# A change to a kernel

A Trainium2 kernel in raw Bass. Each change is traced through the code before it is run; then its result is given, and at the end why.

## The inputs

From the reference program:

~~~python
kernel_name = 'mk_decoder_postln_d1_seqx_r8_e9cbe8'
~~~

The reference program's inputs, by name, type and shape:

~~~text
x: float32 [8, 128, 128]
ctx_1024: float32 [8, 128, 128]
L0_attn_qkv_w: float32 [384, 128]
L0_attn_qkv_b: float32 [384]
L0_attn_proj_w: float32 [128, 128]
L0_attn_proj_b: float32 [128]
L0_attn_rel_emb: float32 [16, 199, 8]
L0_xattn_wq: float32 [128, 128]
L0_xattn_wk: float32 [128, 128]
L0_xattn_wv: float32 [128, 128]
L0_xattn_wo: float32 [128, 128]
L0_ffn_router_w: float32 [64, 128]
L0_ffn_correction_bias: float32 [64]
L0_ffn_up_w: float32 [64, 128, 64]
L0_ffn_down_w: float32 [64, 64, 128]
L0_ffn_shared_up_w: float32 [128, 256]
L0_ffn_shared_down_w: float32 [256, 128]
~~~

## The kernel

This version passes the check below. Parts that the changes do not touch are left out, as marked.

~~~python
from contextlib import ExitStack
import concourse.bass as bass
from concourse import mybir
F32 = mybir.dt.float32
BF16 = mybir.dt.bfloat16
F16 = mybir.dt.float16
F32R = mybir.dt.float32r
ALU = mybir.AluOpType
ACT = mybir.ActivationFunctionType
AX = mybir.AxisListType
NB, L, D = 8, 128, 128
H, HD = 16, 8
NG, GH = 4, 4
MAX_REL = 100
NREL = 2 * MAX_REL - 1
REL0 = L - MAX_REL
NEG = 1.0e8
CAUSAL = -1.0e30
SCALE = float(HD) ** -0.5
EPS = 1e-5
TINY = 1e-18
E, TOPK, EG, TOPG = 64, 8, 8, 4
ES = E // EG
IM = 64
NPAIR = E // 2
NSH = 2
ROUTE_SCALE = 2.5
HB = 4
HT = HB * L
NV = HD + 1
NU = NB * NG
STAGES = 2 * NU
LT = 2
LV = LT + 1
MOE0 = STAGES + 1
CH = NPAIR + NSH
ROOTS, ROOT_RING = 2, 5
ROOT_SETS = NPAIR // ROOTS
EARLY = 2 * ROOTS
LD = 4
STEPS = MOE0 + 2 * CH + LD
R = LD + 1
PARTS = 14
GATHERED, BACK, TURN, PROJ, LOG, TOKENS, USE = 7, 8, 9, 10, 11, 12, 13
BATCHES = [(range(0, 2), 1.25), (range(2, 4), 2.5), (range(4, 6), 1.2), (range(6, 8), 1.2)]
ROUTE0 = [NG * (NB + seqs[-1]) + USE + 1 for seqs, _ in BATCHES]
ROUTE0[3] += 3
def part_step(q, part):
    return ROUTE0[q] + int(min(part, PARTS - 2) / BATCHES[q][1]) + (part == PARTS - 1)
ROOTS_AT = [part_step(q, PARTS - 1) for q in range(len(BATCHES))]
CT = [ROOTS_AT[1] + 1, ROOTS_AT[3] + 1]
def at_step(s, offset):
    B, rest = divmod(s - offset, NG)
    return B if rest == 0 and 0 <= B < 2 * NB else None
def issued(s, offset):
    return max(0, min((s - offset) // NG + 1, 2 * NB))
REPS = 4
ROWS = REPS * HD
RING = 3
REST2 = 2 * NB
BS, BX, BP, BO, BM, BN = (1, 4, 0), 2, 3, 5, 6, 7
BH = (0, 1, 3, 4)
PREP_BANKS = [0, 1, 2, 3, 4, 6, 7]
TASKS = (["w_self", "x0", "x1", "q0", "q1", "rel", "k0", "k1", "v0", "v1", "w_cross", "ctx0", "ctx1",
          "vc0", "vc1", "w_router"]
         + [f"bias{n}" for n in range(L // 4)]
         + ["kc0", "kc1"])
def by_vector(task):
    if task.startswith("bias"):
        i = 4 * int(task[4:])
        return i < REL0 or i >= MAX_REL
    return task in ("w_self", "rel", "v0", "v1")
def out_count(task, vector):
    return sum(by_vector(t) == vector for t in TASKS[:TASKS.index(task) + 1])
def piece(n):
    size = 2 * E * IM // NB
    return n // (NB // 2), slice(n % (NB // 2) * size, (n % (NB // 2) + 1) * size)
def h_bank(k):
    return (0, 1)[k % 2] if k < NSH + EARLY else BH[k % len(BH)]
def early_bank(c):
    return (3, 4)[c % 2]
def loads_of(n):
    return n // ROOT_RING + 1 - (n % ROOT_RING < EARLY // ROOTS)
def units_before(sets):
    f, m = sets // ROOT_SETS, sets % ROOT_SETS
    return f * CH + (NSH + m * ROOTS if m else 0)
def probs_by_vector(U):
    return U % 4 != 3 if U < NU else U % 4 == 0
def head_of(g, h4):
    return 4 * h4 + g
def probs_copied(U):
    v = probs_by_vector(U)
    return v, sum(probs_by_vector(n) == v for n in range(U + 1))
def decoder_layer(nc, x, ctx_in, qkv_w, qkv_b, proj_w, proj_b, rel_emb, wq, wk, wv, wo,
                  router_w, corr, up_w, down_w, sh_up, sh_down, out):
    with ExitStack() as ctx:
        def sb(name, shape, dt=F32):
            return ctx.enter_context(nc.sbuf_tensor(name, shape, dt))
        def sem(name):
            return ctx.enter_context(nc.semaphore(name))
        ps = [ctx.enter_context(nc.psum_tensor(f"bank{n}", [128, 512], F32)) for n in range(8)]
        with ExitStack() as first:
            def sb1(name, shape, dt=F32):
                return first.enter_context(nc.sbuf_tensor(name, shape, dt))
# ... lines 105 to 113 left out
        x2_hi = sb("x2_hi", [128, NB * L], F32R)
# ... lines 115 to 117 left out
        with ExitStack() as second:
            def sb2(name, shape, dt=F32):
                return second.enter_context(nc.sbuf_tensor(name, shape, dt))
# ... lines 121 to 136 left out
        ident = sb("ident", [128, 128])
# ... lines 138 to 156 left out
        wc_t = sb("wc_t", [128, 4, D])
        rw_t = sb("rw_t", [128, E])
        rel_t = sb("rel_t", [128, 2 * L])
        x_t = sb("x_t", [128, NB * L])
        q_t = sb("q_t", [128, NB * L])
# ... lines 162 to 168 left out
        q_dram, qc_dram = (nc.dram_tensor(f"{n}_dram", (2, D, NB * L), F32, kind="Internal").ap() for n in ("q", "qc"))
        k_dram, kc_dram = (nc.dram_tensor(f"{n}_dram", (REPS, D, NB * L), F32, kind="Internal").ap() for n in ("k", "kc"))
# ... lines 171 to 182 left out
        x2_t = x_t
        r_exp = sb("r_exp", [128, HB, E])
# ... lines 185 to 203 left out
        root = sb("root", [128, HB, E])
        root_t = q_lo[0:E, :]
        tiny_col = sb("tiny_col", [128, 1])
        root_dram = nc.dram_tensor("root_dram", (E, NB * L), F32, kind="Internal").ap()
# ... lines 208 to 245 left out
        xt_ready = sem("xt_ready")
# ... lines 247 to 252 left out
        roots_kept = sem("roots_kept")
# ... lines 254 to 267 left out
        on_ready = sem("on_ready")
        mom_ready = sem("mom_ready")
# ... lines 270 to 280 left out
        exp_done = sem("exp_done")
        pt_out_a = sem("pt_out_a")
        ot_out = sem("ot_out")
        ont_out = sem("ont_out")
        rstd_ready = sem("rstd_ready")
        xt_out = sem("xt_out")
        qc_out = sem("qc_out")
        logit_exp = sem("logit_exp")
        ct_out = sem("ct_out")
# ... lines 290 to 294 left out
        def bank_of(task):
            return ps[PREP_BANKS[TASKS.index(task) % len(PREP_BANKS)]]
        @block.sync
        def _(sp):
# ... lines 299 to 316 left out
            sp.dma_start(shared[:, 1, :].rearrange("p (c d) -> p c d", c=NSH),
                         sh_down.rearrange("(c i) d -> i c d", c=NSH)).then_inc(ld["sdn"], 16)
            def keep(store, parts, what, cols, kept):
                for part in parts:
                    sp.dma_start(store[part, :, cols], what[:, cols]).then_inc(kept, 16)
            def gather(B):
                b, r = B % NB, B % RING
                cols = slice(b * L, (b + 1) * L)
                if B >= RING:
                    sp.wait_ge(scores_ready, NG * (B - RING + 1))
                queries, keys = (q_dram, k_dram) if B < NB else (qc_dram, kc_dram)
                for rep in range(2):
# ... lines 329 to 335 left out
            def load_piece(n):
                if n >= 2:
                    sp.wait_ge(w_split, n - 1)
                way, cols = piece(n)
                if way == 0:
                    sp.dma_start(incoming[:, n % 2, :].rearrange("p (e i) -> p e i", i=IM),
                                 up_w[cols.start // IM:cols.stop // IM].rearrange("e d i -> d e i"))\
                        .then_inc(ld[f"piece{n % 2}"], 16)
                else:
                    sp.dma_start(incoming[:, n % 2, :].rearrange("p (c d) -> p c d", d=D),
                                 down_w.rearrange("(c e) i d -> (e i) c d", e=2)[:, cols.start // D:cols.stop // D])\
                        .then_inc(ld[f"piece{n % 2}"], 16)
# ... lines 348 to 365 left out
            for B in range(RING, 2 * NB):
# ... lines 367 to 375 left out
                    keep(kc_dram, (2, 3), kc_t, every, kc_kept)
                if 0 <= B - 7 < NB:
                    b = B - 7
                    cols = slice(b * L, (b + 1) * L)
                    sp.wait_ge(qc_split, 2 * (b + 1))
                    keep(qc_dram, (0,), q_hi, cols, qc_kept[b % 2])
                    keep(qc_dram, (1,), q_lo, cols, qc_kept[b % 2])
                if 2 <= B - 7 < NB:
                    load_piece(B - 7)
            for f in range(2):
                cols = slice(f * HT, (f + 1) * HT)
                sp.wait_ge(ct_out, f + 1)
                if f == 0:
                    sp.wait_ge(w_split, NB)
                    sp.wait_ge(pv_done, STAGES)
                sp.dma_start(root_dram[:, cols], root_t[:, cols]).then_inc(roots_kept, 16)
                sp.wait_ge(roots_kept, 16 * (f + 1))
                for m in range(ROOT_SETS):
                    n = f * ROOT_SETS + m
                    if n < EARLY // ROOTS:
                        continue
                    if n >= ROOT_RING:
                        sp.wait_ge(scaled_ready, units_before(n - ROOT_RING + 1))
                    some = root_dram[2 * ROOTS * m:2 * ROOTS * (m + 1), cols].rearrange("(c e) t -> e c t", e=2)
                    for e in range(2):
                        sp.dma_start(roots[e * IM:(e + 1) * IM, n % ROOT_RING], some[e].partition_broadcast(IM))\
                            .then_inc(roots_here[n % ROOT_RING], 16)
            for f in range(2):
# ... lines 404 to 408 left out
        def _(pool):
            chain = [0]
            def link(ins):
                chain[0] += 1
                ins.then_inc(pool_chain, 1)
                pool.wait_ge(pool_chain, chain[0])
            link(nc.gpsimd.memset(ident[:, :], 0.0))
            nc.gpsimd.affine_select(out=ident[:, :], in_=ident[:, :], compare_op=ALU.not_equal, fill=1.0,
                                    base=0, pattern=[[-1, 128]], channel_multiplier=1).then_inc(ident_made, 1)
            pool.wait_ge(ident_made, 1)
            nc.gpsimd.tensor_copy(identb[:, :], ident[:, :]).then_inc(pads_made, 1)
            nc.gpsimd.memset(tiny_col[:, :], TINY).then_inc(pads_made, 1)
            nc.gpsimd.memset(rel_t[:, :], 0.0).then_inc(pads_made, 1)
# ... lines 422 to 437 left out
            pool.wait_ge(q_high, 1)
            nc.gpsimd.tensor_tensor(q_lo[:, :].bitcast(F32R), q_t[:, :], q_hi[:, :], ALU.subtract).then_inc(q_split, 1)
            pool.wait_ge(k_high, 1)
            nc.gpsimd.tensor_tensor(k_t[:, :].bitcast(F32R), k_t[:, :], k_hi[:, :], ALU.subtract).then_inc(k_split, 1)
# ... lines 442 to 448 left out
            nc.gpsimd.memset(k_bd2[:, :, :, :].bitcast(F32), 0.0).then_inc(zeroed, 1)
            pool.wait_ge(out_a, sum(not by_vector(t) for t in TASKS))
            pool.wait_ge(k_kept, 16 * REPS)
            nc.gpsimd.tensor_copy(k_hi[:, :].bitcast(F32R), kc_t[:, :]).then_inc(k_split, 1)
            pool.wait_ge(k_split, 2)
            nc.gpsimd.tensor_tensor(kc_t[:, :].bitcast(F32R), kc_t[:, :], k_hi[:, :], ALU.subtract).then_inc(k_split, 1)
            for B in range(2 * NB):
                if 0 <= B - 5 < NB:
                    b = B - 5
                    cols = slice(b * L, (b + 1) * L)
                    pool.wait_ge(qc_out, b + 1)
                    if b == 0:
                        pool.wait_ge(q_kept, 16 * 2)
                    nc.gpsimd.tensor_copy(q_hi[:, cols].bitcast(F32R), q_t[:, cols]).then_inc(qc_split, 1)
                    pool.wait_ge(qc_split, 2 * b + 1)
                    nc.gpsimd.tensor_tensor(q_lo[:, cols].bitcast(F32R), q_t[:, cols], q_hi[:, cols], ALU.subtract)\
                        .then_inc(qc_split, 1)
                if B >= NB:
# ... lines 467 to 476 left out
                    pool.wait_ge(ld[f"piece{b % 2}"], 16 * (b // 2 + 1))
                    nc.gpsimd.tensor_copy(w_hi[:, way, cols], incoming[:, b % 2]).then_inc(w_high, 1)
                    pool.wait_ge(w_high, b + 1)
                    nc.gpsimd.tensor_tensor(w_lo[:, way, cols], incoming[:, b % 2], w_hi[:, way, cols],
                                            ALU.subtract).then_inc(w_split, 1)
            for k in range(-1, 2 * CH):
                if k in (-1, REST2):
                    for b in range(0 if k < 0 else HB, HB if k < 0 else NB):
                        cols = slice(b * L, (b + 1) * L)
                        pool.wait_ge(xt_out, NB + b + 1)
                        nc.gpsimd.tensor_tensor(x2_lo[:, cols], x2_t[:, cols], x2_hi[:, cols],
                                                ALU.subtract).then_inc(x2_split, 1)
# ... lines 489 to 495 left out
        def _(pe):
            def start(task):
                n = TASKS.index(task)
                if n >= len(PREP_BANKS):
                    before = TASKS[n - len(PREP_BANKS)]
                    v = by_vector(before)
                    pe.wait_ge(out_v if v else out_a, out_count(before, v))
            def transposes(task, blocks, rows=128):
                start(task)
                for n, src in enumerate(blocks):
                    cols = src.shape[0]
                    last = nc.tensor.transpose(bank_of(task)[:, n * 128:n * 128 + cols], src, ident[0:cols, 0:cols])
                last.then_inc(task_done, 1)
            def project(task, w, src, half):
                start(task)
                nc.tensor.matmul(bank_of(task)[:, :], w, src[:, half * HT:(half + 1) * HT],
                                 start=True, stop=True).then_inc(task_done, 1)
            def values(task, w, src, half):
                start(task)
                for n in range(HB):
                    b = half * HB + n
                    last = nc.tensor.matmul(bank_of(task)[:, n * D:(n + 1) * D], src[:, b * L:(b + 1) * L], w,
                                            start=True, stop=True)
                last.then_inc(task_done, 1)
# ... lines 520 to 527 left out
            pe.wait_ge(bias_ordered, 1)
            nc.tensor.transpose(ps[5][:, 0:2], qkvb_perm[:, :], ident[0:2, 0:2]).then_inc(bias_col, 1)
            pe.wait_ge(out_v, out_count("w_self", True))
            pe.wait_ge(out_a, out_count("x0", False))
            project("q0", w_t[:, 0, :], x_t, 0)
# ... lines 533 to 550 left out
            transposes("w_router", [rw_raw[:, :]])
            pe.wait_ge(out_v, out_count("rel", True))
            for n in range(L // 4):
                start(f"bias{n}")
# ... lines 555 to 564 left out
            pe.wait_ge(out_v, sum(by_vector(t) for t in TASKS))
            pe.wait_ge(out_a, sum(not by_vector(t) for t in TASKS) - 2)
            pe.wait_ge(bank_zero, 1)
            pe.wait_ge(consts_made, 1)
            pe.wait_ge(pads_made, 4)
            def product(bank, w, act, first, last):
                for n, (a, b) in enumerate(((0, 0), (1, 0), (0, 1))):
                    ins = nc.tensor.matmul(bank, w[a], act[b], start=(first and n == 0), stop=(last and n == 2),
                                           skip_group_check=True)
                return ins
            def scores(U):
                B, g = U // NG, U % NG
                b, r, bank = B % NB, B % RING, ps[BS[U % 3]]
                if U == 2:
                    pe.wait_ge(out_a, sum(not by_vector(t) for t in TASKS))
                if U >= 3:
                    pe.wait_ge(exp_done, U - 2)
                if g == 0:
                    pe.wait_ge(stack_here[r], 16 * (2 + GH) * (B // RING + 1))
# ... lines 584 to 588 left out
                else:
                    nc.tensor.matmul(bank[:, :].rearrange("p (h j) -> p h j", h=GH), identb[:, :],
                                     causal[:, :].unsqueeze(1).broadcast_to([128, GH, L]), start=True, stop=False,
                                     skip_group_check=True)
                nc.tensor.matmul(bank[:, :], q_stk[r][:, g, :], k_bd[r][:, g].rearrange("p h j -> p (h j)"),
                                 start=False, stop=True, skip_group_check=True).then_inc(scores_ready, 1)
            def wait_probs(U):
                v, n = probs_copied(U)
                pe.wait_ge(pt_out_v if v else pt_out_a, n)
            def transpose_probs(U):
                pe.wait_ge(exp_done, U + 1)
                if U >= 1:
                    wait_probs(U - 1)
                for h4 in range(GH):
                    last = nc.tensor.transpose(ps[BP][:, h4 * L:(h4 + 1) * L],
                                               probs[:, U % 3, h4 * L:(h4 + 1) * L], ident[:, :])
                last.then_inc(probst_ready, 1)
            def values_of(U):
                B, g = U // NG, U % NG
                wait_probs(U)
                if g == 0 and B >= 1:
                    pe.wait_ge(ot_out, B)
                for h4 in range(GH):
                    last = nc.tensor.matmul(ps[BO][32 * h4:32 * h4 + NV, g * L:(g + 1) * L],
                                            v_aug[:, B // NB, B % NB, head_of(g, h4), :],
                                            probs_t[:, U % 3, h4 * L:(h4 + 1) * L], start=True, stop=True)
                last.then_inc(pv_done, 1)
            def back(B):
                pe.wait_ge(ot_out, B + 1)
                if B >= 1:
                    pe.wait_ge(on_ready, B)
                for g in range(NG):
                    last = nc.tensor.transpose(ps[BM][:, g * 128:(g + 1) * 128], o_t[:, B % 2, g * 128:(g + 1) * 128],
                                               ident[:, :])
                last.then_inc(back_ready, 1)
            def turn_outputs(B):
                pe.wait_ge(on_ready, B + 1)
                if B >= 1:
                    pe.wait_ge(xt_out, B)
                if NG * B + TURN > CT[0]:
                    pe.wait_ge(ct_out, 1)
                nc.tensor.transpose(ps[BN][:, 0:128], o_norm[:, B % 2, :], ident[:, :]).then_inc(ont_ready, 1)
            def read_tokens(B):
                pe.wait_ge(qc_out, B + 1) if B < NB else pe.wait_ge(logit_exp, B - NB + 1)
            def output_projection(B):
                pe.wait_ge(ont_out, B + 1)
                if B >= 1:
                    pe.wait_ge(mom_ready, B)
                if B >= 1:
                    read_tokens(B - 1)
                w = w_t[:, 3, :] if B < NB else wc_t[:, 3, :]
                nc.tensor.matmul(ps[BX][:, 0:D], on_t[:, B % 2, :], w, start=True, stop=True)\
                    .then_inc(proj_ready, 1)
            def turn_tokens(B):
                pe.wait_ge(x_norm, B + 1)
                src = (x1_tok if B < NB else x2_tok)[:, B % NB, :]
                pe.wait_ge(ont_out, B + 1)
                if NG * B + TOKENS > CT[0]:
                    pe.wait_ge(ct_out, 1)
                nc.tensor.transpose(ps[BN][:, 0:D], src, ident[:, :]).then_inc(xt_ready, 1)
            def use_tokens(B):
                b = B % NB
                pe.wait_ge(xt_out, B + 1)
                pe.wait_ge(mom_ready, B + 1)
                if B < NB:
                    nc.tensor.matmul(ps[BX][:, 0:L], wc_t[:, 0, :], x1_t[:, b % 2, :], start=True, stop=True)\
                        .then_inc(q_ready, 1)
                else:
                    nc.tensor.matmul(ps[BX][:, 0:E], x2_t[:, b * L:(b + 1) * L], rw_t[:, :],
                                     start=True, stop=True).then_inc(logit_ready, 1)
            def turn_weights(f):
                pe.wait_ge(root_ready, 2 * (f + 1))
                pe.wait_ge(ont_out, issued(CT[f], TURN))
                pe.wait_ge(xt_out, issued(CT[f], TOKENS))
                for n in range(HB):
                    last = nc.tensor.transpose(ps[BN][0:E, n * L:(n + 1) * L], root[:, n, :], ident[:, :])
                last.then_inc(ct_ready, 1)
            def expert_up(k):
                f, c = k // CH, k % CH - NSH
                if k < 2:
                    pe.wait_ge(exp_done, STAGES - 1 + k)
                elif k < NSH + EARLY + 2:
                    pe.wait_ge(scaled_ready, k - 1)
                else:
                    pe.wait_ge(scaled_ready, k - len(BH) + 1)
                if c == -NSH:
                    pe.wait_ge(x2_split, (f + 1) * HB)
                if k == 0:
                    pe.wait_ge(w_split, 1)
                if k == NSH:
                    pe.wait_ge(w_split, NB)
                if c >= 0:
                    w = [t[:, 0, c * 128:(c + 1) * 128] for t in (w_hi, w_lo)]
                else:
                    w = [t[:, 0, (c + NSH) * 128:(c + NSH + 1) * 128] for t in (sh_hi, sh_lo)]
                product(ps[h_bank(k)][:, :], w, [t[:, f * HT:(f + 1) * HT] for t in (x2_hi, x2_lo)],
                        True, True).then_inc(h_ready, 1)
            def spread_root(c):
                if c == 0:
                    wait_probs(STAGES - 1)
                    pe.wait_ge(ct_out, 1)
                    pe.wait_ge(consts_made, 5)
                if c >= 2:
                    pe.wait_ge(root_copied, c - 1)
                nc.tensor.matmul(ps[early_bank(c)][:, :],
                                 pick[:, c, :], root_t[:, 0:HT], start=True, stop=True).then_inc(root_spread, 1)
            def expert_down(k):
                f, c = k // CH, k % CH - NSH
# ... lines 697 to 699 left out
                if k == CH:
                    pe.wait_ge(ct_out, 2)
                if c >= 0:
                    w = [t[:, 1, c * 128:(c + 1) * 128] for t in (w_hi, w_lo)]
                else:
                    w = [t[:, 1, (c + NSH) * 128:(c + NSH + 1) * 128] for t in (sh_hi, sh_lo)]
                product(ps[(BO, BN)[f]][:, :], w, (unit_hi[:, k % R], unit_lo[:, k % R]), c == -NSH,
                        c == NPAIR - 1).then_inc(down_done, 1)
            def turn_y(f):
                pe.wait_ge(y_out_t, f + 1)
                if f == 0:
                    pe.wait_ge(on_ready, 2 * NB)
                else:
                    pe.wait_ge(ymom_ready, 1)
                for n in range(HB):
                    last = nc.tensor.transpose(ps[BM][:, n * D:(n + 1) * D], y_t[:, n * L:(n + 1) * L], ident[:, :])
                last.then_inc(yback_ready, 1)
            for s in range(STEPS):
                k = s - MOE0
                if s < STAGES:
                    scores(s)
                if 0 <= k < 2 * CH:
                    expert_up(k)
                if at_step(s, BACK) is not None:
                    back(at_step(s, BACK))
                if at_step(s, PROJ) is not None:
                    output_projection(at_step(s, PROJ))
                if at_step(s, USE) is not None:
                    use_tokens(at_step(s, USE))
                if 0 <= s - LT < STAGES:
                    transpose_probs(s - LT)
                if at_step(s, TURN) is not None:
                    turn_outputs(at_step(s, TURN))
                if at_step(s, TOKENS) is not None:
                    turn_tokens(at_step(s, TOKENS))
                if 0 <= s - LV < STAGES and (s - LV) % 2 == 1:
                    values_of(s - LV - 1)
                    values_of(s - LV)
                if s in CT:
                    turn_weights(CT.index(s))
                if 0 <= k + 1 - NSH < EARLY:
                    spread_root(k + 1 - NSH)
                if k == CH + LD + 2:
                    turn_y(0)
                if LD <= k:
                    expert_down(k - LD)
            turn_y(1)
        @block.scalar
        def _(act):
            chain = [0]
            def link(ins):
                chain[0] += 1
                ins.then_inc(a_chain, 1)
                act.wait_ge(a_chain, chain[0])
            act.preload_act_table_set("natural_log_exp_and_others")
            def done(task):
                act.wait_ge(task_done, TASKS.index(task) + 1)
                return bank_of(task)[:, :]
            act.wait_ge(ident_made, 1)
            for keys in (k_bd0, k_bd1):
                nc.scalar.mul(keys[:, :, :, :].rearrange("p g h j -> p (g h) j"),
                              ident[:, :].unsqueeze(1).broadcast_to([128, NG * GH, L]), 0.0).then_inc(zeroed, 1)
            nc.scalar.copy(x_t[:, 0:HT], done("x0")).then_inc(out_a, 1)
            nc.scalar.copy(x_t[:, HT:], done("x1")).then_inc(out_a, 1)
            act.wait_ge(bias_col, 1)
            link(nc.scalar.copy(qkvb_col[:, :], ps[5][:, 0:2]))
            nc.scalar.activation(q_t[:, 0:HT], done("q0"), ACT.Identity, bias=qkvb_col[:, 0:1]).then_inc(out_a, 1)
            nc.scalar.activation(q_t[:, HT:], done("q1"), ACT.Identity, bias=qkvb_col[:, 0:1]).then_inc(out_a, 1)
            link(nc.scalar.mul(kb_col[:, :], qkvb_col[:, 1:2], SCALE))
            for f in range(2):
                nc.scalar.activation(k_t[:, f * HT:(f + 1) * HT], done(f"k{f}"), ACT.Identity, bias=kb_col[:, :],
                                     scale=SCALE).then_inc(out_a, 1)
            for c in range(2):
                nc.scalar.copy(wc_t[:, c, :].rearrange("p (d h) -> p h d", h=H),
                               done("w_cross")[:, c * D:(c + 1) * D].rearrange("p (h d) -> p h d", h=H))
            nc.scalar.copy(wc_t[:, 2:4, :].rearrange("p c d -> p (c d)"), done("w_cross")[:, 2 * D:4 * D])\
                .then_inc(out_a, 1)
            nc.scalar.copy(ctx_t[:, 0:HT], done("ctx0")).then_inc(out_a, 1)
            nc.scalar.copy(ctx_t[:, HT:], done("ctx1")).then_inc(out_a, 1)
            for f in range(2):
                nc.scalar.copy(v_aug[:, 1, f * HB:(f + 1) * HB, :, 0:HD].rearrange("p b h d -> p (b h) d"),
                               done(f"vc{f}").rearrange("p (n d) -> p n d", d=HD)).then_inc(out_a, 1)
            nc.scalar.copy(rw_t[:, :], done("w_router")[:, 0:E]).then_inc(out_a, 1)
            act.wait_ge(out_a, out_count("k1", False))
            nc.scalar.copy(q_hi[:, :].bitcast(F32R), q_t[:, :]).then_inc(q_high, 1)
            nc.scalar.copy(k_hi[:, :].bitcast(F32R), k_t[:, :]).then_inc(k_high, 1)
            for n in range(L // 4):
                if not by_vector(f"bias{n}"):
                    nc.scalar.copy(pos[:, :, 4 * n:4 * n + 4],
                                   done(f"bias{n}").rearrange("p (i r) -> p r i", i=4)).then_inc(out_a, 1)
            act.wait_ge(k_kept, 16 * REPS)
            nc.scalar.mul(kc_t[:, 0:HT], done("kc0"), SCALE).then_inc(out_a, 1)
            nc.scalar.mul(kc_t[:, HT:], done("kc1"), SCALE).then_inc(out_a, 1)
            act.wait_ge(consts_made, 4)
            def exps(U):
                act.wait_ge(max_ready, U + 1)
                if U >= 3:
                    act.wait_ge(probst_ready, U - 2)
                for h4 in range(GH):
                    last = nc.scalar.activation(probs[:, U % 3, h4 * L:(h4 + 1) * L],
                                                ps[BS[U % 3]][:, h4 * L:(h4 + 1) * L], ACT.Exp,
                                                bias=neg_max[:, U % 4, h4:h4 + 1])
                last.then_inc(exp_done, 1)
            def probs_out(U):
                act.wait_ge(probst_ready, U + 1)
                if U >= 3:
                    act.wait_ge(pv_done, U - 2)
                nc.scalar.copy(probs_t[:, U % 3, :], ps[BP][:, :]).then_inc(pt_out_a, 1)
            def outputs_out(B):
                act.wait_ge(pv_done, NG * (B + 1))
                if B >= 2:
                    act.wait_ge(back_ready, B - 1)
                nc.scalar.copy(o_t[:, B % 2, :], ps[BO][:, :]).then_inc(ot_out, 1)
            def turned_out(B):
                act.wait_ge(ont_ready, B + 1)
                if B >= 2:
                    act.wait_ge(proj_ready, B - 1)
                nc.scalar.copy(on_t[:, B % 2, :], ps[BN][:, 0:128]).then_inc(ont_out, 1)
            def log_variance(B):
                act.wait_ge(mom_ready, B + 1)
                chain[0] += 1
                nc.scalar.activation(ln_var[:, B % 2], moments[:, B % 2, 1:2], ACT.Ln, bias=eps_col[:, :])\
                    .then_inc(a_chain, 1)
            def deviation(B):
                act.wait_ge(a_chain, chain[0])
                nc.scalar.activation(rstd[:, B % 2], ln_var[:, B % 2], ACT.Exp, scale=-0.5).then_inc(rstd_ready, 1)
            def tokens_out(B):
                act.wait_ge(xt_ready, B + 1)
                b = B % NB
                if 2 <= B < NB:
                    act.wait_ge(q_ready, B - 1)
                if B == NB:
                    act.wait_ge(task_done, len(TASKS))
                dst = x1_t[:, b % 2, :] if B < NB else x2_t[:, b * L:(b + 1) * L]
                if B >= NB:
                    nc.scalar.copy(x2_hi[:, b * L:(b + 1) * L], ps[BN][:, 0:D])
                nc.scalar.copy(dst, ps[BN][:, 0:D]).then_inc(xt_out, 1)
            def queries_out(B):
                b = B % NB
                if B < NB:
                    act.wait_ge(q_ready, b + 1)
                    if b == 0:
                        act.wait_ge(q_split, 1)
                    nc.scalar.copy(q_t[:, b * L:(b + 1) * L], ps[BX][:, 0:L]).then_inc(qc_out, 1)
                else:
                    act.wait_ge(logit_ready, b + 1)
                    if b in (HB, HB + 2):
                        act.wait_ge(exp_read, (b - HB) // 2 + 1)
                    nc.scalar.activation(r_exp[:, b % HB, :], ps[BX][:, 0:E], ACT.Exp, scale=-1.0)\
                        .then_inc(logit_exp, 1)
            def weights_out(f):
                act.wait_ge(ct_ready, f + 1)
                if f == 0:
                    for n in range(2):
                        act.wait_ge(qc_kept[n], 16 * 2 * (NB // 2))
                nc.scalar.copy(root_t[:, f * HT:(f + 1) * HT], ps[BN][0:E, :]).then_inc(ct_out, 1)
            def first_roots(q):
                seqs = BATCHES[q][0]
                at = slice(seqs[0] % HB, seqs[0] % HB + len(seqs))
                act.wait_ge(comb_ready, q + 1)
                link(nc.scalar.activation(comb_ln[:, at, :], comb[:, at, :], ACT.Ln, bias=tiny_col[:, :]))
                nc.scalar.activation(root0[:, at, :], comb_ln[:, at, :], ACT.Exp, scale=0.5)
                nc.scalar.activation(root_inv[:, at, :], comb_ln[:, at, :], ACT.Exp, scale=-0.5).then_inc(root_newton, 1)
            def root_out(c):
                if c == 0:
                    act.wait_ge(w_split, NB)
                act.wait_ge(root_spread, c + 1)
                nc.scalar.copy(roots[:, c // ROOTS, c % ROOTS], ps[early_bank(c)][:, :]).then_inc(root_copied, 1)
            def squares(k):
                act.wait_ge(scaled_ready, k + 1)
                if k >= 3:
                    act.wait_ge(lo_ready, k - 2)
                if k >= R:
                    act.wait_ge(down_done, k - R + 1)
                nc.scalar.activation(unit[:, k % 3], scaled[:, k % 3], ACT.Square)
                nc.scalar.activation(unit_hi[:, k % R], scaled[:, k % 3], ACT.Square).then_inc(hi_ready, 1)
            def y_copy(f):
                act.wait_ge(down_done, (f + 1) * CH)
                if f == 1:
                    act.wait_ge(yback_ready, 1)
                nc.scalar.copy(y_t[:, :], ps[(BO, BN)[f]][:, :]).then_inc(y_out_t, 1)
            def y_deviation(f):
                act.wait_ge(ymom_ready, f + 1)
                link(nc.scalar.activation(y_ln[:, :], y_mom[:, :, 1], ACT.Ln, bias=eps_col[:, :]))
                nc.scalar.activation(y_rstd[:, :], y_ln[:, :], ACT.Exp, scale=-0.5).then_inc(yrstd_ready, 1)
            for s in range(STEPS):
                k = s - MOE0
                if at_step(s, LOG) is not None:
                    log_variance(at_step(s, LOG))
                if at_step(s, GATHERED) is not None:
                    outputs_out(at_step(s, GATHERED))
                if s in ROOTS_AT:
                    first_roots(ROOTS_AT.index(s))
                if s - 1 in CT:
                    weights_out(CT.index(s - 1))
                if 0 <= s - LT < STAGES and not probs_by_vector(s - LT):
                    probs_out(s - LT)
                if at_step(s, TURN) is not None:
                    turned_out(at_step(s, TURN))
                if at_step(s, LOG) is not None:
                    deviation(at_step(s, LOG))
                if at_step(s, TOKENS) is not None:
                    tokens_out(at_step(s, TOKENS))
                if at_step(s, USE) is not None:
                    queries_out(at_step(s, USE))
                if s < STAGES:
                    exps(s)
                if 0 <= k < 2 * CH:
                    squares(k)
                if 0 <= k + 1 - NSH < EARLY:
                    root_out(k + 1 - NSH)
                if k == CH + LD:
                    y_copy(0)
                if k == CH + LD + 5:
                    y_deviation(0)
            y_copy(1)
            y_deviation(1)
        @block.vector
        def _(dve):
            chain = [0]
            def link(ins):
                chain[0] += 1
                ins.then_inc(v_chain, 1)
                dve.wait_ge(v_chain, chain[0])
            def mark(ins):
                chain[0] += 1
                ins.then_inc(v_chain, 1)
            def settle():
                if chain[0]:
                    dve.wait_ge(v_chain, chain[0])
            def done(task):
                dve.wait_ge(task_done, TASKS.index(task) + 1)
                return bank_of(task)[:, :]
            nc.vector.memset(ps[BO][:, :], 0.0).then_inc(bank_zero, 1)
            dve.wait_ge(ident_made, 1)
            nc.vector.tensor_reduce(head_mask[:, :], ident[:, :].rearrange("p (d h) -> p h d", h=H), AX.X, ALU.add).then_inc(heads_made, 1)
            dve.wait_ge(ld["qkvb"], 16)
            nc.vector.tensor_copy(qkvb_perm[:, :].rearrange("p (d h) -> p h d", h=H),
# ... lines 938 to 954 left out
            def spread_queries(c):
                if c >= 2:
                    dve.wait_ge(task_done, TASKS.index(f"bias{8 * (c - 1) - 1}") + 1)
                src = q_t[:, 32 * NB * c:32 * NB * (c + 1)].rearrange("p (i b) -> p i b", b=NB)
                for h in range(H):
                    last = nc.vector.tensor_scalar(q_spread[:, c % 2, :, h * NB:(h + 1) * NB], src,
                                                   head_mask[:, h:h + 1], None, ALU.mult)
                last.then_inc(spread_ready, 1)
            def values_out(half):
                nc.vector.tensor_tensor(v_aug[:, 0, half * HB:(half + 1) * HB, :, 0:HD],
                                        done(f"v{half}").rearrange("p (b h d) -> p b h d", b=HB, h=H),
                                        vb_row[:, :].rearrange("p (h d) -> p h d", h=H).unsqueeze(1)
                                        .broadcast_to([128, HB, H, HD]), ALU.add).then_inc(out_v, 1)
            def bias_out(n):
                nc.vector.tensor_tensor(pos[:, :, 4 * n:4 * n + 4], done(f"bias{n}").rearrange("p (i r) -> p r i", i=4),
                                        rel_mask[:, 4 * n:4 * n + 4].unsqueeze(1).broadcast_to([128, H * NB, 4]),
                                        ALU.add).then_inc(out_v, 1)
# ... lines 972 to 988 left out
            def maxima(U):
                dve.wait_ge(scores_ready, U + 1)
                if U >= 4:
                    dve.wait_ge(exp_done, U - 3)
                nc.vector.tensor_reduce(neg_max[:, U % 4, :], ps[BS[U % 3]][:, :].rearrange("p (h j) -> p h j", h=GH),
                                        AX.X, ALU.max, negate=True).then_inc(max_ready, 1)
            def probs_out(U):
                dve.wait_ge(probst_ready, U + 1)
                if U >= 3:
                    dve.wait_ge(pv_done, U - 2)
                nc.vector.tensor_copy(probs_t[:, U % 3, :], ps[BP][:, :]).then_inc(pt_out_v, 1)
            def normalise(B):
                dve.wait_ge(back_ready, B + 1)
                if B >= 2:
                    dve.wait_ge(ont_ready, B - 1)
                o = ps[BM][:, :].rearrange("p (h c) -> p h c", h=H)
                link(nc.vector.reciprocal(rden[:, B % 2, :], o[:, :, HD]))
                nc.vector.tensor_tensor(o_norm[:, B % 2, :].rearrange("p (h g d) -> p g h d", h=GH, g=NG),
                                        o[:, :, 0:HD].rearrange("p (g h) d -> p g h d", g=NG),
                                        rden[:, B % 2, :].rearrange("p (g h) -> p g h", g=NG).unsqueeze(3)
                                        .broadcast_to([128, NG, GH, HD]), ALU.mult).then_inc(on_ready, 1)
            def residual(B):
                dve.wait_ge(proj_ready, B + 1)
                if B == 0:
                    dve.wait_ge(xb_made, 1)
                base = (x_tok if B < NB else x1_tok)[:, B % NB, :]
                link(nc.vector.tensor_tensor(res[:, B % 2, :], ps[BX][:, 0:D], base, ALU.add))
                link(nc.vector.bn_stats(stats[:, B % 2, :], res[:, B % 2, :]))
                nc.vector.bn_aggr(moments[:, B % 2, :], stats[:, B % 2, :]).then_inc(mom_ready, 1)
            def layer_norm(B):
                dve.wait_ge(rstd_ready, B + 1)
                dst = (x1_tok if B < NB else x2_tok)[:, B % NB, :]
                nc.vector.tensor_scalar(dst, res[:, B % 2, :], moments[:, B % 2, 0:1], rstd[:, B % 2, :],
                                        ALU.subtract, ALU.mult).then_inc(x_norm, 1)
            def route(q, part):
# ... lines 1024 to 1027 left out
                if part == 0:
                    dve.wait_ge(logit_exp, seqs[-1] + 1)
                    dve.wait_ge(ld["corr"], 16)
                    nc.vector.tensor_scalar(r_one[:, all_n, :], r_exp[:, all_n, :], 1.0, None, ALU.add)\
# ... lines 1032 to 1097 left out
            def units(k):
                f, c = k // CH, k % CH - NSH
                dve.wait_ge(h_ready, k + 1)
                if k >= 3:
                    dve.wait_ge(hi_ready, k - 2)
                h = ps[h_bank(k)][:, :]
                if c >= 0:
                    n = f * ROOT_SETS + c // ROOTS
                    if n < EARLY // ROOTS:
                        dve.wait_ge(root_copied, c + 1)
                    else:
                        dve.wait_ge(roots_here[n % ROOT_RING], 32 * loads_of(n))
                    ins = nc.vector.scalar_tensor_tensor(scaled[:, k % 3], h, 0.0, roots[:, n % ROOT_RING, c % ROOTS],
                                                         ALU.max, ALU.mult)
                else:
                    ins = nc.vector.tensor_scalar(scaled[:, k % 3], h, 0.0, None, ALU.max)
                ins.then_inc(scaled_ready, 1)
            def y_residual(f, part):
                if part == 1:
# ... lines 1117 to 1121 left out
                    last.then_inc(ymom_ready, 1)
                    return
                dve.wait_ge(yback_ready, f + 1)
                if f:
                    dve.wait_ge(yrstd_ready, 1)
                link(nc.vector.tensor_tensor(y_res[:, :, :].rearrange("p n d -> p (n d)"), ps[BM][:, :],
                                             x2_tok[:, f * HB:(f + 1) * HB, :].rearrange("p n d -> p (n d)"), ALU.add))
            def y_norm(f):
                dve.wait_ge(yrstd_ready, f + 1)
                for n in range(HB):
                    last = nc.vector.tensor_scalar(y_out[:, f * HB + n, :], y_res[:, n, :], y_mom[:, n, 0:1],
                                                   y_rstd[:, n:n + 1], ALU.subtract, ALU.mult)
                last.then_inc(y_done, 1)
            for s in range(STEPS):
                k = s - MOE0
                if s < STAGES:
                    maxima(s)
                if at_step(s, PROJ) is not None:
                    residual(at_step(s, PROJ))
                if 0 <= s - LT < STAGES and probs_by_vector(s - LT):
                    probs_out(s - LT)
                if at_step(s, BACK) is not None:
                    normalise(at_step(s, BACK))
                if at_step(s, LOG) is not None:
                    layer_norm(at_step(s, LOG))
                if 0 <= k < 2 * CH:
                    units(k)
                for q in range(len(BATCHES)):
                    for part in range(PARTS):
                        if s == part_step(q, part):
                            route(q, part)
                if k == CH + LD + 3:
                    y_residual(0, 0)
                if k == CH + LD + 4:
                    y_residual(0, 1)
                if k == CH + LD + 6:
                    y_norm(0)
# ... lines 1159 to 1161 left out
_INS = ["x", "ctx_1024", "L0_attn_qkv_w", "L0_attn_qkv_b", "L0_attn_proj_w", "L0_attn_proj_b", "L0_attn_rel_emb",
        "L0_xattn_wq", "L0_xattn_wk", "L0_xattn_wv", "L0_xattn_wo", "L0_ffn_router_w", "L0_ffn_correction_bias",
        "L0_ffn_up_w", "L0_ffn_down_w", "L0_ffn_shared_up_w", "L0_ffn_shared_down_w"]
def kernel(**inputs):
# ... lines 1166 to 1171 left out
    for name in _INS:
        a = _np.ascontiguousarray(inputs[name])
        arrays[f"in_{name}"] = a
        args.append(nc.dram_tensor(f"in_{name}", a.shape, _mybir.dt.from_np(a.dtype), kind="ExternalInput").ap())
    args.append(nc.dram_tensor("out_0", (NB, L, D), F32, kind="ExternalOutput").ap())
# ... lines 1177 to 1180 left out
~~~

## The check

Each version is built for the chip and then run in the instruction-level simulator with its race detector on. The run must end, and the outputs must be finite and agree with the reference within bounds. A version can fail by a data race, a semaphore race, a deadlock, NaN or inf, wrong values, a read of memory that it has not written, or a refusal by the build. The simulator fills memory that was never written with NaN and refuses most reads of bytes that still belong to an earlier tile.

## Change 1, to the kernel above

~~~diff
--- before.py
+++ after.py
@@ -41,7 +41,7 @@
 STEPS = MOE0 + 2 * CH + LD
 R = LD + 1
 PARTS = 14
-GATHERED, BACK, TURN, PROJ, LOG, TOKENS, USE = 7, 8, 9, 10, 11, 12, 13
+GATHERED, BACK, TURN, TURNED, PROJ, LOG, NORM, TOKENS, USE = 6, 8, 9, 8, 10, 10, 11, 12, 13
 BATCHES = [(range(0, 2), 1.25), (range(2, 4), 2.5), (range(4, 6), 1.2), (range(6, 8), 1.2)]
 ROUTE0 = [NG * (NB + seqs[-1]) + USE + 1 for seqs, _ in BATCHES]
 ROUTE0[3] += 3
@@ -385,10 +385,10 @@
             for f in range(2):
                 cols = slice(f * HT, (f + 1) * HT)
                 sp.wait_ge(ct_out, f + 1)
+                sp.dma_start(root_dram[:, cols], root_t[:, cols]).then_inc(roots_kept, 16)
                 if f == 0:
                     sp.wait_ge(w_split, NB)
                     sp.wait_ge(pv_done, STAGES)
-                sp.dma_start(root_dram[:, cols], root_t[:, cols]).then_inc(roots_kept, 16)
                 sp.wait_ge(roots_kept, 16 * (f + 1))
                 for m in range(ROOT_SETS):
                     n = f * ROOT_SETS + m
@@ -613,10 +613,14 @@
                                             v_aug[:, B // NB, B % NB, head_of(g, h4), :],
                                             probs_t[:, U % 3, h4 * L:(h4 + 1) * L], start=True, stop=True)
                 last.then_inc(pv_done, 1)
+            def read_tokens(B):
+                pe.wait_ge(qc_out, B + 1) if B < NB else pe.wait_ge(logit_exp, B - NB + 1)
             def back(B):
                 pe.wait_ge(ot_out, B + 1)
                 if B >= 1:
                     pe.wait_ge(on_ready, B)
+                if B >= 2:
+                    read_tokens(B - 2)
                 for g in range(NG):
                     last = nc.tensor.transpose(ps[BM][:, g * 128:(g + 1) * 128], o_t[:, B % 2, g * 128:(g + 1) * 128],
                                                ident[:, :])
@@ -624,42 +628,39 @@
             def turn_outputs(B):
                 pe.wait_ge(on_ready, B + 1)
                 if B >= 1:
-                    pe.wait_ge(xt_out, B)
+                    pe.wait_ge(ont_out, B)
                 if NG * B + TURN > CT[0]:
                     pe.wait_ge(ct_out, 1)
                 nc.tensor.transpose(ps[BN][:, 0:128], o_norm[:, B % 2, :], ident[:, :]).then_inc(ont_ready, 1)
-            def read_tokens(B):
-                pe.wait_ge(qc_out, B + 1) if B < NB else pe.wait_ge(logit_exp, B - NB + 1)
             def output_projection(B):
                 pe.wait_ge(ont_out, B + 1)
                 if B >= 1:
                     pe.wait_ge(mom_ready, B)
                 if B >= 1:
-                    read_tokens(B - 1)
+                    pe.wait_ge(xt_out, B)
                 w = w_t[:, 3, :] if B < NB else wc_t[:, 3, :]
                 nc.tensor.matmul(ps[BX][:, 0:D], on_t[:, B % 2, :], w, start=True, stop=True)\
                     .then_inc(proj_ready, 1)
             def turn_tokens(B):
                 pe.wait_ge(x_norm, B + 1)
                 src = (x1_tok if B < NB else x2_tok)[:, B % NB, :]
-                pe.wait_ge(ont_out, B + 1)
-                if NG * B + TOKENS > CT[0]:
-                    pe.wait_ge(ct_out, 1)
-                nc.tensor.transpose(ps[BN][:, 0:D], src, ident[:, :]).then_inc(xt_ready, 1)
+                pe.wait_ge(mom_ready, B + 1)
+                nc.tensor.transpose(ps[BX][:, 0:D], src, ident[:, :]).then_inc(xt_ready, 1)
             def use_tokens(B):
                 b = B % NB
                 pe.wait_ge(xt_out, B + 1)
-                pe.wait_ge(mom_ready, B + 1)
+                pe.wait_ge(on_ready, min(B + 2, 2 * NB))
+                if B >= 1:
+                    read_tokens(B - 1)
                 if B < NB:
-                    nc.tensor.matmul(ps[BX][:, 0:L], wc_t[:, 0, :], x1_t[:, b % 2, :], start=True, stop=True)\
+                    nc.tensor.matmul(ps[BM][:, 0:L], wc_t[:, 0, :], x1_t[:, b % 2, :], start=True, stop=True)\
                         .then_inc(q_ready, 1)
                 else:
-                    nc.tensor.matmul(ps[BX][:, 0:E], x2_t[:, b * L:(b + 1) * L], rw_t[:, :],
+                    nc.tensor.matmul(ps[BM][:, 0:E], x2_t[:, b * L:(b + 1) * L], rw_t[:, :],
                                      start=True, stop=True).then_inc(logit_ready, 1)
             def turn_weights(f):
                 pe.wait_ge(root_ready, 2 * (f + 1))
                 pe.wait_ge(ont_out, issued(CT[f], TURN))
-                pe.wait_ge(xt_out, issued(CT[f], TOKENS))
                 for n in range(HB):
                     last = nc.tensor.transpose(ps[BN][0:E, n * L:(n + 1) * L], root[:, n, :], ident[:, :])
                 last.then_inc(ct_ready, 1)
@@ -709,6 +710,7 @@
                 pe.wait_ge(y_out_t, f + 1)
                 if f == 0:
                     pe.wait_ge(on_ready, 2 * NB)
+                    read_tokens(2 * NB - 1)
                 else:
                     pe.wait_ge(ymom_ready, 1)
                 for n in range(HB):
@@ -722,16 +724,16 @@
                     expert_up(k)
                 if at_step(s, BACK) is not None:
                     back(at_step(s, BACK))
+                if at_step(s, TURN) is not None:
+                    turn_outputs(at_step(s, TURN))
                 if at_step(s, PROJ) is not None:
                     output_projection(at_step(s, PROJ))
+                if 0 <= s - LT < STAGES:
+                    transpose_probs(s - LT)
+                if at_step(s, TOKENS) is not None:
+                    turn_tokens(at_step(s, TOKENS))
                 if at_step(s, USE) is not None:
                     use_tokens(at_step(s, USE))
-                if 0 <= s - LT < STAGES:
-                    transpose_probs(s - LT)
-                if at_step(s, TURN) is not None:
-                    turn_outputs(at_step(s, TURN))
-                if at_step(s, TOKENS) is not None:
-                    turn_tokens(at_step(s, TOKENS))
                 if 0 <= s - LV < STAGES and (s - LV) % 2 == 1:
                     values_of(s - LV - 1)
                     values_of(s - LV)
@@ -832,20 +834,20 @@
                     act.wait_ge(task_done, len(TASKS))
                 dst = x1_t[:, b % 2, :] if B < NB else x2_t[:, b * L:(b + 1) * L]
                 if B >= NB:
-                    nc.scalar.copy(x2_hi[:, b * L:(b + 1) * L], ps[BN][:, 0:D])
-                nc.scalar.copy(dst, ps[BN][:, 0:D]).then_inc(xt_out, 1)
+                    nc.scalar.copy(x2_hi[:, b * L:(b + 1) * L], ps[BX][:, 0:D])
+                nc.scalar.copy(dst, ps[BX][:, 0:D]).then_inc(xt_out, 1)
             def queries_out(B):
                 b = B % NB
                 if B < NB:
                     act.wait_ge(q_ready, b + 1)
                     if b == 0:
                         act.wait_ge(q_split, 1)
-                    nc.scalar.copy(q_t[:, b * L:(b + 1) * L], ps[BX][:, 0:L]).then_inc(qc_out, 1)
+                    nc.scalar.copy(q_t[:, b * L:(b + 1) * L], ps[BM][:, 0:L]).then_inc(qc_out, 1)
                 else:
                     act.wait_ge(logit_ready, b + 1)
                     if b in (HB, HB + 2):
                         act.wait_ge(exp_read, (b - HB) // 2 + 1)
-                    nc.scalar.activation(r_exp[:, b % HB, :], ps[BX][:, 0:E], ACT.Exp, scale=-1.0)\
+                    nc.scalar.activation(r_exp[:, b % HB, :], ps[BM][:, 0:E], ACT.Exp, scale=-1.0)\
                         .then_inc(logit_exp, 1)
             def weights_out(f):
                 act.wait_ge(ct_ready, f + 1)
@@ -886,22 +888,22 @@
                 k = s - MOE0
                 if at_step(s, LOG) is not None:
                     log_variance(at_step(s, LOG))
-                if at_step(s, GATHERED) is not None:
-                    outputs_out(at_step(s, GATHERED))
+                if at_step(s, TOKENS) is not None:
+                    tokens_out(at_step(s, TOKENS))
+                if at_step(s, USE) is not None:
+                    queries_out(at_step(s, USE))
                 if s in ROOTS_AT:
                     first_roots(ROOTS_AT.index(s))
                 if s - 1 in CT:
                     weights_out(CT.index(s - 1))
                 if 0 <= s - LT < STAGES and not probs_by_vector(s - LT):
                     probs_out(s - LT)
-                if at_step(s, TURN) is not None:
-                    turned_out(at_step(s, TURN))
+                if at_step(s, GATHERED) is not None:
+                    outputs_out(at_step(s, GATHERED))
+                if at_step(s, TURNED) is not None:
+                    turned_out(at_step(s, TURNED))
                 if at_step(s, LOG) is not None:
                     deviation(at_step(s, LOG))
-                if at_step(s, TOKENS) is not None:
-                    tokens_out(at_step(s, TOKENS))
-                if at_step(s, USE) is not None:
-                    queries_out(at_step(s, USE))
                 if s < STAGES:
                     exps(s)
                 if 0 <= k < 2 * CH:
@@ -1136,14 +1138,14 @@
                 k = s - MOE0
                 if s < STAGES:
                     maxima(s)
+                if at_step(s, BACK) is not None:
+                    normalise(at_step(s, BACK))
                 if at_step(s, PROJ) is not None:
                     residual(at_step(s, PROJ))
                 if 0 <= s - LT < STAGES and probs_by_vector(s - LT):
                     probs_out(s - LT)
-                if at_step(s, BACK) is not None:
-                    normalise(at_step(s, BACK))
-                if at_step(s, LOG) is not None:
-                    layer_norm(at_step(s, LOG))
+                if at_step(s, NORM) is not None:
+                    layer_norm(at_step(s, NORM))
                 if 0 <= k < 2 * CH:
                     units(k)
                 for q in range(len(BATCHES)):
~~~

### Trace

**Step 1, the diff.**
1. Constants: GATHERED 7→6, new TURNED=8, PROJ and LOG=10 (old 10, 11), new NORM=11. BACK 8, TURN 9, TOKENS 12 and USE 13 keep their values (old TURN 9, PROJ 10).
2. SP: the `root_dram` store moves ahead of the `w_split` and `pv_done` waits.
3. `back`: adds `read_tokens(B - 2)`.
4. `turn_outputs`: waits `ont_out` B instead of `xt_out` B.
5. `output_projection`: waits `xt_out` B instead of `read_tokens(B - 1)`.
6. `turn_tokens`: writes bank BX (2), not BN (7), waits `mom_ready`, and loses its `ct_out` wait.
7. `use_tokens`: writes BM (6), not BX, and waits `on_ready` and `read_tokens(B - 1)`.
8. `turn_weights`: loses its `xt_out` wait. `turn_y(0)` gains `read_tokens(15)`.
9. PE order: back, turn_outputs, projection, transpose_probs, turn_tokens, use_tokens.
10. ACT: reads BX and BM. Its order becomes log_variance, tokens_out, queries_out, first_roots, weights_out, probs_out, outputs_out, turned_out at TURNED, deviation, exps.
11. DVE: normalise goes before residual, and layer_norm runs at NORM.

**Step 2, constants.** Nine names take 6, 8, 9, 8, 10, 10, 11, 12, 13, so the tuple unpacks. STAGES = 64 and MOE0 = 65. ROUTE0 = 4·(8+last)+14 gives 50, 58, 66 and 74+3 = 77. For q=1, part 13 the step is 58 + int(12/2.5) + 1 = 58+4+1 = 63. For q=3 it is 77+10+1 = 88. Hence `CT` = [64, 89].

**Step 3, SP store.** The store reads `root_t[:, cols]`, which `weights_out(f)` writes before `ct_out` f+1. `sp.wait_ge(ct_out, f + 1)` still stands before the store, and `roots_kept` is still awaited before the loads. Closed.

**Step 4, outputs_out one step earlier.** For B=0, ACT step 6 waits `pv_done` 4. PE step 6 issues `values_of(2)` and `values_of(3)`. U=3 belongs to ACT (`U % 4 != 3` is false), and its `probs_out(3)` runs at ACT step 5. For the cross half, U=35 belongs to DVE at step 37, and PE step 38 uses it. `transpose_probs(4)` on PE step 6 needs `exp_done` 5, from ACT step 4. Nothing there needs ACT step 6 to finish.

**Step 5, banks.** Does BM mix two uses? `back(B)` at 4B+8 waits `on_ready` B and `read_tokens(B-2)`. `use_tokens(B-1)` at 4B+9 waits `on_ready` B+1, so `normalise(B)` has read BM. `back(B+1)` then waits `read_tokens(B-1)`. These lines close the cycle of uses.

BX: `turn_tokens(B)` waits `mom_ready` B+1, after the residual's read. The next projection waits `xt_out` B+1, after the token copies. The copy into `x2_hi` goes before the incrementing copy on ACT, whose queue the Trainium skill's PSUM page calls strict FIFO.

BN: each `turn_outputs(B)` waits `ont_out` B, and `turn_weights(0)` waits `ont_out` issued(64, 9) = 55//4+1 = 14, the count of all turns issued so far. The bank uses are ordered.

**Step 6, turned_out before its producer's step.** TURNED=8 puts `turned_out(B)` on ACT at 4B+8, while PE issues `turn_outputs(B)` at 4B+9. Does PE need anything later from ACT?

For B=0, ACT step 8 is blocked before `exps(8)`. PE step 8 needs `exp_done` 6 for `scores(8)` and 7 for `transpose_probs(6)`, both satisfied by ACT steps up to 6. PE step 9 needs `exp_done` 7 for `scores(9)`. Then `turn_outputs(0)` waits `on_ready` 1, from `normalise(0)` at DVE step 8, after `maxima(8)`, which needs `scores(8)` only. PE gets through, so the first trip runs.

In a middle trip, B=7, ACT step 36 also has `tokens_out(6)`. It needs PE's `turn_tokens(6)` at step 36, which needs `layer_norm(6)` at DVE 35 and `deviation(6)` at ACT 34. That trip runs as well.

**Step 7, step 10's chain.** `log_variance(0)` at ACT step 10 waits `mom_ready` 1. PE step 10 issues the projection after `ont_out` 1 (ACT 8), then DVE step 10 runs the residual. `maxima(10)` needs `scores(10)`, which needs `exp_done` 8, i.e. `exps(7)`. Satisfied.

**Step 8, the same turn near CT.** `turn_outputs` retains `if NG * B + TURN > CT[0]: pe.wait_ge(ct_out, 1)`. For B=13 the sum is 61, so there is no wait. For B=14 it is 56+9 = 65 > 64, so PE at step 65 waits `ct_out` 1.

`ct_out` is incremented only in `weights_out`, and `if s - 1 in CT` places `weights_out(0)` at ACT step 65. What precedes it on ACT? At step 64, `at_step(64, TURNED)` = (64−8)/4 = 14, so `turned_out(14)` comes first. It does `act.wait_ge(ont_ready, 15)`.

`ont_ready` rises only by `turn_outputs`, once per B. Its 15th increment is from B=14, on PE behind the `ct_out` wait. Thus ACT 64 waits for PE 65, and PE 65 waits for ACT 65. Each instruction stream stops at its own wait.

The old TURN=9 on ACT put `turned_out(14)` at step 65 behind `weights_out(0)` in the printed order, so the cycle is new.

**Step 9, could another event release it?** `turn_weights(0)` at PE step 64 increments `ct_ready`, not `ct_out`. Its consumer `weights_out(0)` is the instruction that ACT never reaches. No printed line raises `ct_out` or `ont_ready` elsewhere, and neither depends on timing.

**Step 10, remaining places before the block.** `first_roots(0)` at ACT 60 now follows `tokens_out(12)`, which needs PE 60 and `layer_norm(12)` at DVE 59, neither waiting on DVE 60. `on_t`, `o_t` and `o_norm` keep their two-slot waits (`proj_ready` B−1, `back_ready` B−1, `ont_ready` B−1). `route`, `scores` and `gather` are partly left out; nothing printed in them touches this cycle.

**Step 11, forecast.** One fault ranks first and holds on every schedule: `turned_out(14)` against `turn_outputs(14)` through `ct_out`. No earlier race was found in the re-banked PSUM uses. The forecast is a deadlock between ACT and PE around step 64/65.

Verdict before the run: it deadlocks (chance of passing: 3 in 100).

### Result

The version deadlocked.

~~~text
DeadlockException: Deadlock detected!
simulate(): machine quiescent with 16 timeline(s) still parked — deadlock:
  Core 0: PE waits for ACT, ACT waits for PE.
  Core 0: PE is stuck at I-2238 (Matmult, kernel.py:634): ct_out (Sem198) is 0 and must be >= 1. ACT I-3648 (Tensor
~~~

## Trying a fix

Step 8: PE's Matmult lacks `ct_out` (Sem198) 0→1 in `turn_outputs(14)`; the ACT line is cut. `queries_out(13)` at ACT 65 hides the same cycle before `weights_out(0)`. Running `weights_out` at step 64, before `turned_out(14)`, cures both; TURNED=9 would cure one.

~~~diff
--- before.py
+++ after.py
@@ -895,6 +895,6 @@
                 if s in ROOTS_AT:
                     first_roots(ROOTS_AT.index(s))
-                if s - 1 in CT:
-                    weights_out(CT.index(s - 1))
+                if s in CT:
+                    weights_out(CT.index(s))
                 if 0 <= s - LT < STAGES and not probs_by_vector(s - LT):
                     probs_out(s - LT)
~~~

At ACT 64 `weights_out(0)` needs `turn_weights(0)`, the end of PE 64, whose ACT inputs come from step 63 or earlier or from `tokens_out(13)`, which stands first. `ct_out` then rises before `turned_out(14)` and `queries_out(13)`. `weights_out(1)` at 89 needs PE 89, whose `expert_up(24)` needs only `scaled_ready` 21. The risk is a wait in the left-out `route` lines or a race in the re-banked uses; no printed line shows either, so passing is likely. Chance of passing: 85 in 100.

The patched version passed the check.

The run confirms that the patched order ends and agrees within bounds; it was not run on a chip, and `queries_out(13)` was never tested alone. The patch cures the cycle and keeps the bank and step moves. It adds an order: ACT's `probs_out(62)` and `squares(24)` now follow PE's transposes of steps 64 and 89. The forecast's "or from `tokens_out(13)`" is false: nothing at PE 64 waits for that copy.

## Why change 1 failed

The rule comes from the code: each engine meets its waits in program order, so a one-off signal must be raised before its engine reaches any wait that depends on it. In the starting kernel, `turned_out(14)` and `queries_out(13)` both ran at ACT step 65 behind `weights_out(0)`, so PE's guard could be met. A chip would hang too: by the code `ct_out` cannot rise while ACT waits for `ont_ready` 15, and `ont_ready` cannot reach 15 while PE waits for `ct_out`, and the Trainium skill's page on hangs names unsatisfiable waits as a cause.

The trace in hindsight. The forecast was right, and step 8 decided it; the message confirms the PE half.

Step 4 is false at "U=35 belongs to DVE at step 37": for U ≥ 32, `probs_by_vector` tests `U % 4 == 0`, and 35 % 4 = 3, so ACT copies it, also at step 37. PE's use at step 38 stands, and the finding does not depend on it. Step 6 says that `maxima(8)` needs `scores(8)` only; it also waits `exp_done` 5, which ACT step 4 has met, so its conclusion stands.

Step 10 names the left-out parts, but the cycle rests on printed lines. The trace did not name `queries_out(13)`, a second wait before `weights_out(0)` that depends on the same guard; a repair that moved only `turned_out` would have met it. The patched version keeps the BX and BM reassignment, which supports step 5's closing for those banks in the simulator.

To carry over. When a change moves waits or work within an engine's program, take each wait that now stands before a one-off signal on that engine and follow it to its producer, at the first trip where a guard on that signal applies. The producer may stand behind that guard, whichever PSUM bank it uses.
